# A change to a kernel

A Trainium2 kernel in raw Bass. Each change is traced through the code before it is run; then its result is given, and at the end why.

## The inputs

From the reference program:

~~~python
kernel_name = 'mk_cond_resid_d2_seqx_r2_091e92'
~~~

The reference program's inputs, by name, type and shape:

~~~text
x: float32 [8, 512, 2048]
itok_B_4_50: int32 [8]
itok_B_0_7: int32 [8]
L0_cond_A: float32 [64, 2048, 16]
L0_cond_B: float32 [64, 16, 2048]
L1_cond_W: float32 [2048, 2048]
L1_cond_Wr: float32 [8, 2048]
L1_cond_A: float32 [8, 16, 2048]
L1_cond_B: float32 [8, 2048, 16]
~~~

## The kernel

This version passes the check below. Parts that the changes do not touch are left out, as marked.

~~~python
import concourse.bass as bass
from concourse import mybir
from contextlib import ExitStack
class Count:
    def __init__(self, sem, per, start=0, step=1):
        self.sem, self.per, self.start, self.step = sem, per, start, step
    def after(self, batch, n):
        return (batch * self.per + (self.start + n)) * self.step
def adapted_moe_lora_kernel(nc, x, adapter_ids, language_ids, A0, B0, W, Wr, A, Bm, out):
    f32, f32r, i32, u32 = mybir.dt.float32, mybir.dt.float32r, mybir.dt.int32, mybir.dt.uint32
    ALU = mybir.AluOpType
    ACT = mybir.ActivationFunctionType
    P = 128
    NB, T, D = x.shape
    NAD, _, R = A0.shape
    E = Wr.shape[0]
    LANG_BIAS, SCALING = 5.0, 2.0
    KT = D // P
    TT = T // P
    CW = 512
    NC = D // CW
    OJ = CW // P
    ER = E * R
    NAUX = ER + E
    AW = NAUX + R
    LOW = 256
    PPC = KT + 1
    PIECES = NC * PPC
    RING = 4
    AHEAD = RING - 1
    PAIRS = NC * KT // 2
    WBUF = 4
    XQ = 4
    NXQ = KT // XQ
    assert NB * R == P and ER == P and PIECES % RING == 0 and PAIRS % WBUF == 0 and TT == OJ == 4
    wt_scr = nc.dram_tensor("wt_scr", (NC, KT // 2, P, 2, CW), f32, kind="Internal").ap()
    g_scr = nc.dram_tensor("g_scr", (2, P, D + NAUX), f32, kind="Internal").ap()
    ctx = ExitStack()
    with ctx:
        def sem(name):
            return ctx.enter_context(nc.semaphore(name))
        def sb(name, shape, dt, c=ctx):
            return c.enter_context(nc.sbuf_tensor(name, shape, dt))
        ident = sb("ident", [P, P], f32)
        iota = sb("iota", [P, E], f32)
        bias = sb("bias", [P, NB, E], f32)
        awb = sb("awb", [P, KT, 2, AW], f32r)
        b0t = sb("b0t", [P, KT, P], f32)
        bt = sb("bt", [P, D], f32)
        xst = [sb(f"xst{i}", [P, TT, XQ * P], f32) for i in range(2)]
        w32 = [sb(f"w32_{i}", [P, 2, CW], f32) for i in range(WBUF)]
        wst = sb("wst", [P, RING, CW], f32)
        a0n = wst[:, :, :].rearrange("p a n -> p (a n)").rearrange("p (k n) -> p k n", k=KT)
        d_a0 = sem("d_a0")
        d_x = [sem(f"d_x{i}") for i in range(2)]
        d_raw = [sem(f"d_raw{i}") for i in range(WBUF)]
        x_in = [Count(s, NXQ // 2, step=16) for s in d_x]
        x_v = x.rearrange("b (t p) n -> b p t n", p=P)
        raw_v = W.rearrange("(c j p) (m n) -> c m p j n", c=NC, p=P, n=2 * P)
        def raw_load(e, b, n):
            if n >= WBUF:
                e.wait_ge(c_wt, 2 * (n - WBUF) + 2)
            c, m = divmod(n, KT // 2)
            e.dma_start(raw(n), raw_v[c, m]).then_inc(d_raw[n % WBUF], 16)
        def raw(n):
            return w32[n % WBUF][:, :, :].rearrange("p a n -> p (a n)").rearrange("p (j n) -> p j n", j=OJ)
        s1 = ExitStack()
        with s1:
            an = sb("an", [P, D], f32, s1)
            wrn = sb("wrn", [E, D], f32, s1)
            b0n = sb("b0n", [P, D], f32, s1)
            bn = sb("bn", [P, E, KT, R], f32, s1)
            bnj = sb("bnj", [P, KT, ER], f32, s1)
            ids = sb("ids", [1, NB], i32, s1)
            lid = sb("lid", [P, NB], i32, s1)
            lidf = sb("lidf", [P, NB], f32, s1)
            ioi = sb("ioi", [P, E], i32, s1)
            xp = [s1.enter_context(nc.psum_tensor(f"xp{i}", [P, CW], f32)) for i in range(2)]
            bp = [s1.enter_context(nc.psum_tensor(f"bp{i}", [P, CW], f32)) for i in range(2)]
            d_ids, d_lid, d_a, d_b0, d_bn = (sem(n) for n in ("d_ids", "d_lid", "d_a", "d_b0", "d_bn"))
            c_pool, c_xp, c_xd, c_bp, c_ba, c_b0, c_lang = (
                sem(n) for n in ("c_pool", "c_xp", "c_xd", "c_bp", "c_ba", "c_b0", "c_lang"))
            with nc.Block() as block:
                @block.gpsimd
                def _(e):
                    e.memset(ident[:, :], 0.0).then_inc(c_pool, 1)
                    e.iota(ioi[:, :], pattern=[[1, E]], base=0, channel_multiplier=0).then_inc(c_pool, 1)
                    e.wait_ge(c_pool, 2)
                    e.affine_select(out=ident[:, :], in_=ident[:, :], compare_op=ALU.not_equal, fill=1.0, base=0,
                                    pattern=[[-1, P]], channel_multiplier=1).then_inc(c_pool, 1)
                    e.tensor_copy(iota[:, :], ioi[:, :]).then_inc(c_pool, 1)
                    e.wait_ge(d_bn, 16)
                    for m in range(E):
                        e.tensor_copy(bnj[:, :, m * R:(m + 1) * R], bn[:, m, :, :]).then_inc(c_pool, 1)
                @block.sync
                def _(e):
                    e.dma_start(bn[:, :, :, :], Bm.rearrange("e (p j) r -> p e j r", p=P)).then_inc(d_bn, 16)
                    e.dma_start(an[:, :], A.rearrange("e r d -> (e r) d")).then_inc(d_a, 16)
                    e.dma_start(wrn[:, :], Wr).then_inc(d_a, 16)
                    e.wait_ge(d_a, 32)
                    for q in range(2):
                        e.dma_start(xst[q][:, :, :], x_v[0, :, :, q * XQ * P:(q + 1) * XQ * P]).then_inc(d_x[q], 16)
                    for n in range(WBUF):
                        raw_load(e, 0, n)
                @block.scalar
                def _(e):
                    e.dma_start(ids[:, :], adapter_ids.rearrange("(a n) -> a n", a=1)).then_inc(d_ids, 16)
                    e.dma_start(lid[:, :], language_ids.rearrange("(a n) -> a n", a=1).to_broadcast([P, NB]))\
                     .then_inc(d_lid, 16)
                    e.wait_ge(d_ids, 16)
                    adapter = [e.value_load(ids[0:1, b:b + 1], min_val=0, max_val=NAD - 1) for b in range(NB)]
                    for b, a in enumerate(adapter):
                        e.dma_start(b0n[b * R:(b + 1) * R, :], B0[bass.ds(a, 1), :, :].rearrange("a r d -> (a r) d"))\
                         .then_inc(d_b0, 16)
                    for b, a in enumerate(adapter):
                        e.dma_start(a0n[:, :, b * R:(b + 1) * R],
                                    A0[bass.ds(a, 1), :, :].rearrange("a (k p) r -> p (a k) r", p=P))\
                         .then_inc(d_a0, 16)
                    bt_v = bt[:, :].rearrange("c (p j) -> c j p", j=KT)
                    for q in range(KT // 4):
                        e.wait_ge(c_bp, q + 1)
                        e.copy(bt_v[:, 4 * q:4 * q + 4, :],
                               bp[q % 2][:, :].rearrange("c (j p) -> c j p", j=4)).then_inc(c_ba, 1)
                    for k in range(KT):
                        e.wait_ge(c_xp, k + 1)
                        e.copy(awb[:, k, 0, 0:NAUX], xp[k % 2][:, 0:NAUX])
                        e.copy(b0t[:, k, :], xp[k % 2][:, NAUX:NAUX + P]).then_inc(c_b0, 1)
                    e.wait_ge(c_b0, KT)
                    e.copy(awb[:, :, 0, NAUX:AW], b0t[:, :, 0:R]).then_inc(c_b0, 1)
                @block.vector
                def _(e):
                    e.wait_ge(c_pool, 4)
                    e.wait_ge(d_lid, 16)
                    e.tensor_copy(lidf[:, :], lid[:, :]).then_inc(c_lang, 1)
                    e.wait_ge(c_lang, 1)
                    e.tensor_tensor(out=bias[:, :, :], in0=iota[:, :].unsqueeze(1).to_broadcast([P, NB, E]),
                                    in1=lidf[:, :].unsqueeze(2).to_broadcast([P, NB, E]), op=ALU.is_equal)\
                     .then_inc(c_lang, 1)
                    e.wait_ge(c_lang, 2)
                    e.tensor_scalar(bias[:, :, :], bias[:, :, :], LANG_BIAS, None, ALU.mult).then_inc(c_lang, 1)
                    for k in range(KT):
                        e.wait_ge(c_b0, k + 1)
                        e.tensor_tensor(out=awb[:, k, 1, 0:NAUX], in0=xp[k % 2][:, 0:NAUX],
                                        in1=awb[:, k, 0, 0:NAUX].bitcast(f32), op=ALU.subtract).then_inc(c_xd, 1)
                    e.wait_ge(c_b0, KT + 1)
                    e.tensor_tensor(out=awb[:, :, 1, NAUX:AW], in0=b0t[:, :, 0:R],
                                    in1=awb[:, :, 0, NAUX:AW].bitcast(f32), op=ALU.subtract).then_inc(c_xd, 1)
                @block.tensor
                def _(e):
                    e.wait_ge(c_pool, 4 + E)
                    for q in range(KT // 4):
                        if q >= 2:
                            e.wait_ge(c_ba, q - 1)
                        for j in range(4):
                            last = e.transpose(bp[q % 2][:, j * P:(j + 1) * P], bnj[:, 4 * q + j, :], ident[:, :])
                        last.then_inc(c_bp, 1)
                    e.wait_ge(d_a, 32)
                    e.wait_ge(d_b0, 16 * NB)
                    for k in range(KT):
                        if k >= 2:
                            e.wait_ge(c_xd, k - 1)
                        cols = slice(k * P, (k + 1) * P)
                        e.transpose(xp[k % 2][:, 0:ER], an[:, cols], ident[:, :])
                        e.transpose(xp[k % 2][:, ER:NAUX], wrn[:, cols], ident[0:E, 0:E])
                        e.transpose(xp[k % 2][:, NAUX:NAUX + P], b0n[:, cols], ident[:, :]).then_inc(c_xp, 1)
        xh = sb("xh", [P, KT, T], f32r)
        xl = sb("xl", [P, KT, T], f32r)
        a0h = sb("a0h", [P, KT, P], f32r)
        a0l = sb("a0l", [P, KT, P], f32r)
        gs = sb("gs", [P, 2, CW], f32r)
        gx = sb("gx", [P, 2, NAUX], f32)
        wh = sb("wh", [P, RING, CW], f32r)
        wl = sb("wl", [P, RING, CW], f32r)
        g48 = sb("g48", [P, D + NAUX], f32r)
        st48 = sb("st48", [P, TT, P], f32)
        bxt = sb("bxt", [P, T], f32r)
        aux = sb("aux", [P, TT, AW], f32)
        auxl = sb("auxl", [P, TT, AW], f32)
        lg = sb("lg", [P, TT, E], f32)
        mx = sb("mx", [P, TT, E], f32)
        ix = sb("ix", [P, TT, E], u32)
        ixf = sb("ixf", [P, TT, 2], f32)
        df = sb("df", [P, TT], f32)
        ex = sb("ex", [P, TT], f32)
        den = sb("den", [P, TT], f32)
        rec = sb("rec", [P, TT], f32)
        wt2 = sb("wt2", [P, TT, 2], f32)
        oh = sb("oh", [P, TT, 2, E], f32)
        ohw = sb("ohw", [P, TT, 2, E], f32)
        gate = sb("gate", [P, TT, E], f32)
        hg = auxl[:, :, 0:ER]
        hgh = sb("hgh", [P, T], f32r)
        hgl = sb("hgl", [P, T], f32r)
        ost = [sb(f"ost{t}", [P, CW], f32) for t in range(TT)]
        acc = [ctx.enter_context(nc.psum_tensor(f"acc{t}", [P, CW], f32)) for t in range(TT)]
        pa = ctx.enter_context(nc.psum_tensor("pa", [P, TT, CW], f32))
        GB, WB, XB = 1, 2, 3
        c_wt, c_diag, c_wc, c_a0, c_gx, c_gm, c_gh, c_gl, d_gs, d_g48 = (
            sem(n) for n in ("c_wt", "c_diag", "c_wc", "c_a0", "c_gx", "c_gm", "c_gh", "c_gl", "d_gs", "d_g48"))
        d_wst = [sem(f"d_wst{i}") for i in range(2)]
        s_w = [sem(f"s_w{i}") for i in range(WBUF)]
        s_o = [sem(f"s_o{t}") for t in range(TT)]
        s_g = sem("s_g")
        s_z = sem("s_z")
        w_in = [Count(s, PAIRS // WBUF, -(PAIRS // WBUF), step=16) for s in s_w]
        o_out = [Count(s, NC, 1, step=16) for s in s_o]
        g_in = Count(s_g, 3, -3, step=16)
        made_hi = Count(sem("s_wh"), PIECES)
        made_lo = Count(sem("s_wl"), PIECES)
        used = Count(sem("s_pe"), PIECES, AHEAD + 1)
        summed = Count(sem("s_acc"), NC * TT)
        ev_act = Count(sem("s_eva"), NC * TT // 2, 2)
        ev_dve = Count(sem("s_evd"), NC * TT // 2, 2)
        x_tp = Count(sem("s_tp"), KT)
        x_hi = Count(sem("s_xh"), KT)
        x_lo = Count(sem("s_xl"), KT)
        aux_pe = Count(sem("s_aux"), 4)
        aux_act = Count(sem("s_axa"), 6)
        aux_dve = Count(sem("s_axd"), 13 + 2 * TT)
        b0_act = Count(sem("s_b0a"), 1)
        b0_dve = Count(sem("s_b0d"), 1, 1)
        def chunk_tile(c, t):
            return TT // 2 * c + t // 2 + 1
        class Steps:
            def __init__(self):
                self.queues = {n: [] for n in ("pe", "act", "dve", "sp")}
            def add(self, engine, step, *args):
                self.queues[engine].append((step, args))
            def run(self, engine, e, b):
                for step, args in self.queues[engine]:
                    step(e, b, *args)
        G_ROWS = ((0, 0), (R, 0), (2 * R, 1))
        def first(b):
            return isinstance(b, int) and b == 0
        def x_bank(b, k):
            return WB if first(b) and k % 2 == 0 else XB
        def x_load(e, b, q):
            if q >= 2 or not first(b):
                e.wait_ge(x_tp.sem, x_tp.after(b, (q - 1) * XQ))
            e.dma_start(xst[q % 2][:, :, :],
                        x_v[bass.ds(b, 1), :, :, q * XQ * P:(q + 1) * XQ * P].rearrange("a p t n -> p (a t) n"))\
             .then_inc(x_in[q % 2].sem, 16)
        def x_transpose(e, b, k):
            q = k // XQ
            if k % XQ == 0:
                e.wait_ge(x_in[q % 2].sem, x_in[q % 2].after(b, q // 2 + 1))
            ahead = 2 if first(b) else 1
            if k >= ahead or not first(b):
                e.wait_ge(x_lo.sem, x_lo.after(b, k + 1 - ahead))
            for t in range(TT):
                last = e.transpose(pa[:, x_bank(b, k), t * P:(t + 1) * P], xst[q % 2][:, t, k % XQ * P:(k % XQ + 1) * P],
                                   ident[:, :])
            last.then_inc(x_tp.sem, 1)
        def x_split_hi(e, b, k):
            e.wait_ge(x_tp.sem, x_tp.after(b, k + 1))
            e.copy(xh[:, k, :], pa[:, x_bank(b, k), :]).then_inc(x_hi.sem, 1)
        def x_split_lo(e, b, k):
            e.wait_ge(x_hi.sem, x_hi.after(b, k + 1))
            e.tensor_tensor(out=xl[:, k, :], in0=pa[:, x_bank(b, k), :], in1=xh[:, k, :].bitcast(f32),
                            op=ALU.subtract).then_inc(x_lo.sem, 1)
        def x_block(s, k, shift):
            for engine, step in (("pe", x_transpose), ("act", x_split_hi), ("dve", x_split_lo)):
                s.add(engine, lambda e, b, k, step=step: step(e, b + shift, k), k)
        def w_load(e, b, n):
            c, kk = divmod(n % PAIRS, KT // 2)
            gone = n - WBUF
            if first(b):
                e.wait_ge(c_wt, 2 * gone + 2)
                e.wait_ge(d_wst[n % 2], 16 * (n % PAIRS // 2 + 1))
            else:
                pieces = gone // (KT // 2) * PPC + gone % (KT // 2) * 2 + 2
                e.wait_ge(made_lo.sem, made_lo.after(b, pieces))
            e.dma_start(w32[n % WBUF][:, :, :], wt_scr[c, kk]).then_inc(w_in[n % WBUF].sem, 16)
        def w_source(b, c, k):
            if k == KT:
                return bt[:, c * CW:(c + 1) * CW]
            return wst[:, k % RING, :] if first(b) else w32[k // 2 % WBUF][:, k % 2, :]
        def w_split_hi(e, b, c, k):
            i = c * PPC + k
            if k < KT and first(b):
                e.wait_ge(c_wc, c * KT + k + 1)
            elif k < KT and k % 2 == 0:
                n = c * KT // 2 + k // 2
                e.wait_ge(w_in[n % WBUF].sem, w_in[n % WBUF].after(b, n // WBUF + 1))
            e.wait_ge(used.sem, used.after(b, i + 1 - RING))
            e.copy(wh[:, i % RING, :], w_source(b, c, k)).then_inc(made_hi.sem, 1)
        def w_split_lo(e, b, c, k):
            i = c * PPC + k
            e.wait_ge(made_hi.sem, made_hi.after(b, i + 1))
            e.tensor_tensor(out=wl[:, i % RING, :], in0=w_source(b, c, k), in1=wh[:, i % RING, :].bitcast(f32),
                            op=ALU.subtract).then_inc(made_lo.sem, 1)
        def add_identity(e, b, c, k):
            j, n = k - OJ * c, (c * KT + k) // 2
            if 0 <= j < OJ:
                e.wait_ge(d_raw[n % WBUF], 16 * (n // WBUF + 1))
                block = raw(n)[:, j, k % 2 * P:(k % 2 + 1) * P]
                e.tensor_tensor(out=block, in0=block, in1=ident[:, :], op=ALU.add).then_inc(c_diag, 1)
        def w_transpose(e, b, c, k):
            w, n = c * KT + k, (c * KT + k) // 2
            if k % 2 == 0:
                e.wait_ge(d_raw[n % WBUF], 16 * (n // WBUF + 1))
            if 0 <= k - OJ * c < OJ:
                e.wait_ge(c_diag, k + 1)
            if w == RING:
                e.wait_ge(aux_dve.sem, aux_dve.after(b, 1))
            if w:
                e.wait_ge(c_wc, w)
            else:
                e.wait_ge(x_lo.sem, x_lo.after(0, KT))
            for j in range(OJ):
                last = e.transpose(pa[:, WB, j * P:(j + 1) * P], raw(n)[:, j, k % 2 * P:(k % 2 + 1) * P], ident[:, :])
            last.then_inc(c_wt, 1)
        def w_copy(e, b, c, k):
            w = c * KT + k
            e.wait_ge(c_wt, w + 1)
            if w >= RING:
                e.wait_ge(d_wst[w // 2 % 2], 16 * (w // 4))
                e.wait_ge(made_lo.sem, (w - RING) // KT * PPC + (w - RING) % KT + 1)
            else:
                e.wait_ge(c_a0, 2)
            e.copy(wst[:, k % RING, :], pa[:, WB, :]).then_inc(c_wc, 1)
        def w_store(e, b, n):
            c, m = divmod(n, KT // 2)
            e.wait_ge(c_wc, 2 * n + 2)
            e.dma_start(wt_scr[c, m], wst[:, n % 2 * 2:n % 2 * 2 + 2, :]).then_inc(d_wst[n % 2], 16)
        def a0_hi(e, b):
            e.wait_ge(d_a0, 16 * NB)
            e.copy(a0h[:, :, :], a0n).then_inc(c_a0, 1)
        def a0_lo(e, b):
            e.wait_ge(c_a0, 1)
            e.tensor_tensor(out=a0l[:, :, :], in0=a0n, in1=a0h[:, :, :].bitcast(f32), op=ALU.subtract)\
             .then_inc(c_a0, 1)
        def g_aux(e, b):
            e.wait_ge(c_a0, 2)
            for k in range(KT):
                for s, w in enumerate((a0h, a0l)):
                    last = e.matmul(pa[:, GB, 0:2 * AW], w[:, k, :], awb[:, k, :, :].rearrange("p s n -> p (s n)"),
                                    start=k + s == 0, stop=k == KT - 1 and s == 1)
            last.then_inc(c_gm, 1)
        def g_aux_lo(e, b):
            e.wait_ge(c_gm, 1)
            e.copy(gx[:, 1, :], pa[:, GB, AW:AW + NAUX]).then_inc(c_gx, 1)
        def g_aux_sum(e, b):
            e.wait_ge(c_gx, 1)
            e.tensor_tensor(out=gx[:, 0, :], in0=pa[:, GB, 0:NAUX], in1=gx[:, 1, :], op=ALU.add).then_inc(c_gx, 1)
        def g_products(e, b, c, k):
            i = c * PPC + k
            if k == 0:
                e.wait_ge(c_gl, c + 1)
            e.wait_ge(made_lo.sem, made_lo.after(b, i + 1))
            s = i % RING
            e.matmul(pa[:, GB, :], a0h[:, k, :], wh[:, s, :], start=k == 0, stop=False)
            e.matmul(pa[:, GB, :], a0h[:, k, :], wl[:, s, :], start=False, stop=False)
            last = e.matmul(pa[:, GB, :], a0l[:, k, :], wh[:, s, :], start=False, stop=k == KT - 1)
            if k == KT - 1:
                last.then_inc(c_gm, 1)
        def g_round(r):
            return (pa[:, GB, :], CW, (r - 1) * CW) if r else (gx[:, 0, :], NAUX, D)
        def g_hi(e, b, r):
            source, n, _ = g_round(r)
            e.wait_ge(c_gm, r + 1) if r else e.wait_ge(c_gx, 2)
            if r:
                e.wait_ge(d_gs, 32 * r)
                e.wait_ge(d_g48, 48 * r)
            e.copy(gs[:, 0, 0:n], source).then_inc(c_gh, 1)
        def g_lo(e, b, r):
            source, n, _ = g_round(r)
            e.wait_ge(c_gh, r + 1)
            e.tensor_tensor(out=gs[:, 1, 0:n], in0=source, in1=gs[:, 0, 0:n].bitcast(f32), op=ALU.subtract)\
             .then_inc(c_gl, 1)
        def g_out(e, b, r):
            _, n, at = g_round(r)
            e.wait_ge(c_gl, r + 1)
            for row, part in G_ROWS:
                e.dma_start(g48[row:row + R, at:at + n].bitcast(f32), gs[0:R, part, 0:n].bitcast(f32))\
                 .then_inc(d_g48, 16)
            for part in range(2):
                e.dma_start(g_scr[part, :, at:at + n], gs[:, part, 0:n].bitcast(f32)).then_inc(d_gs, 16)
        def scratch_done(e, b):
            e.wait_ge(d_gs, 32 * (NC + 1))
            for s in d_wst:
                e.wait_ge(s, 16 * PAIRS // 2)
        def three_products(e, o, h, l, s, start):
            e.matmul(o, h, wh[:, s, :], start=start, stop=False)
            e.matmul(o, h, wl[:, s, :], start=False, stop=False)
            return e.matmul(o, l, wh[:, s, :], start=False, stop=False)
        def products(e, b, c, k):
            i = c * PPC + k
            if first(b) and k < KT:
                g_products(e, b, c, k)
            e.wait_ge(made_lo.sem, made_lo.after(b, i + 1))
            if k == KT and c == 0:
                e.wait_ge(aux_dve.sem, aux_dve.after(b, aux_dve.per))
            for t in range(TT):
                toks = slice(t * P, (t + 1) * P)
                if k == 0:
                    ev = (ev_dve, ev_act)[t % 2]
                    e.wait_ge(ev.sem, ev.after(b, chunk_tile(c - 1, t)))
                if k < KT:
                    last = three_products(e, acc[t][:, :], xh[:, k, toks], xl[:, k, toks], i % RING, k == 0)
                else:
                    last = three_products(e, acc[t][:, :], hgh[:, toks], hgl[:, toks], i % RING, False)
                if t == TT - 1:
                    last.then_inc(used.sem, 1)
                if k == KT:
                    if first(b) and t == 0:
                        e.wait_ge(d_g48, 48 * (c + 2))
                    e.matmul(acc[t][:, :], bxt[:, toks], g48[:, c * CW:(c + 1) * CW], start=False, stop=True)\
                     .then_inc(summed.sem, 1)
        def evacuate(e, b, c, t):
            e.wait_ge(summed.sem, summed.after(b, c * TT + t + 1))
            e.wait_ge(o_out[t].sem, o_out[t].after(b, c))
            if t % 2:
                e.copy(ost[t][:, :], acc[t][:, :]).then_inc(ev_act.sem, 1)
            else:
                e.tensor_copy(ost[t][:, :], acc[t][:, :]).then_inc(ev_dve.sem, 1)
        def store(e, b, c, t):
            ev = (ev_dve, ev_act)[t % 2]
            e.wait_ge(ev.sem, ev.after(b, chunk_tile(c, t)))
            e.dma_start(out[bass.ds(b, 1), t * P:(t + 1) * P, c * CW:(c + 1) * CW].rearrange("a p n -> p (a n)"),
                        ost[t][:, :]).then_inc(o_out[t].sem, 16)
        def g_load(e, b):
            e.wait_ge(summed.sem, summed.after(b, 0))
            for row, part in G_ROWS:
                e.dma_start(g48[row:row + R, :].bitcast(f32), g_scr[part, bass.ds(b * R, R), :]).then_inc(s_g, 16)
        def aux_sums(e, b):
            e.wait_ge(b0_dve.sem, b0_dve.after(b, 0))
            for t in range(TT):
                toks = slice(t * P, (t + 1) * P)
                if first(b) and t == GB:
                    e.wait_ge(c_gx, 2)
                if first(b) and t == WB:
                    e.wait_ge(c_wc, RING)
                for k in range(KT):
                    if t == 0:
                        e.wait_ge(x_lo.sem, x_lo.after(b, k + 1))
                    passes = [(xh, 2 * AW), (xl, LOW)]
                    for m, (w, n) in enumerate(passes if k < KT - 1 else passes[::-1]):
                        last = e.matmul(pa[:, t, 0:n], w[:, k, toks],
                                        awb[:, k, :, :].rearrange("p s n -> p (s n)")[:, 0:n],
                                        start=k + m == 0, stop=k == KT - 1 and m == 1)
            last.then_inc(aux_pe.sem, 1)
        def wait_aux(e, b, pe=0, act=0, dve=0):
            for count, n in ((aux_pe, pe), (aux_act, act), (aux_dve, dve)):
                if n:
                    e.wait_ge(count.sem, count.after(b, n))
        def act_1(e, b):
            wait_aux(e, b, pe=1)
            e.copy(auxl[:, :, :], pa[:, :, AW:2 * AW]).then_inc(aux_act.sem, 1)
        def dve_1(e, b):
            wait_aux(e, b, act=1)
            e.tensor_tensor(out=aux[:, :, :], in0=pa[:, :, 0:AW], in1=auxl[:, :, :], op=ALU.add)\
             .then_inc(aux_dve.sem, 1)
        def act_2(e, b):
            wait_aux(e, b, dve=1)
            e.copy(st48[:, :, 0:R].bitcast(f32r), aux[:, :, NAUX:AW]).then_inc(aux_act.sem, 1)
            e.copy(st48[:, :, 2 * R:3 * R].bitcast(f32r), aux[:, :, NAUX:AW]).then_inc(aux_act.sem, 1)
        def dve_2(e, b):
            wait_aux(e, b, act=2)
            e.tensor_tensor(out=st48[:, :, R:2 * R], in0=aux[:, :, NAUX:AW], in1=st48[:, :, 0:R], op=ALU.subtract)\
             .then_inc(aux_dve.sem, 1)
        def pe_2(e, b):
            wait_aux(e, b, act=3, dve=2)
            for t in range(TT):
                last = e.transpose(pa[:, 0, t * P:(t + 1) * P], st48[:, t, :], ident[:, :])
            last.then_inc(aux_pe.sem, 1)
        def act_3(e, b):
            wait_aux(e, b, pe=2)
            e.copy(bxt[:, :], pa[:, 0, :]).then_inc(aux_act.sem, 1)
        def pe_3(e, b):
            wait_aux(e, b, act=4)
            if first(b):
                e.wait_ge(d_g48, 48)
            else:
                e.wait_ge(s_g, g_in.after(b, 3))
            for t in range(TT):
                last = e.matmul(pa[:, t // 2 * XB, t % 2 * NAUX:(t % 2 + 1) * NAUX], bxt[:, t * P:(t + 1) * P], g48[:, D:D + NAUX], start=True, stop=True)
            last.then_inc(aux_pe.sem, 1)
# ... lines 479 to 497 left out
        def act_4(e, b):
            wait_aux(e, b, dve=6 + TT)
            e.activation(ex[:, :], df[:, :], ACT.Exp).then_inc(aux_act.sem, 1)
# ... lines 501 to 530 left out
        def pe_4(e, b):
            wait_aux(e, b, dve=N5)
            for t in range(TT):
                last = e.transpose(pa[:, 0, t * P:(t + 1) * P], hg[:, t, :], ident[:, :])
            last.then_inc(aux_pe.sem, 1)
        def act_5(e, b):
            wait_aux(e, b, pe=4)
            e.copy(hgh[:, :], pa[:, 0, :]).then_inc(aux_act.sem, 1)
        def dve_6(e, b):
            wait_aux(e, b, act=6)
            e.tensor_tensor(out=hgl[:, :], in0=pa[:, 0, :], in1=hgh[:, :].bitcast(f32), op=ALU.subtract)\
             .then_inc(aux_dve.sem, 1)
        aux_dve.per = N5 + 1
        def next_b0_hi(e, b):
            wait_aux(e, b, pe=1)
            e.copy(awb[:, :, 0, NAUX:AW], b0t[:, :, bass.ds((b + 1) * R, R)]).then_inc(b0_act.sem, 1)
        def next_b0_lo(e, b):
            e.wait_ge(b0_act.sem, b0_act.after(b, 1))
            e.tensor_tensor(out=awb[:, :, 1, NAUX:AW], in0=b0t[:, :, bass.ds((b + 1) * R, R)],
                            in1=awb[:, :, 0, NAUX:AW].bitcast(f32), op=ALU.subtract).then_inc(b0_dve.sem, 1)
        AUX_AT = {1: (("pe", pe_2), ("act", act_3)),
# ... lines 552 to 556 left out
        def make(s, i):
            if i < PIECES and pieces[i][1] < KT:
                c, k = pieces[i]
                s.add("pe", w_transpose, c, k)
                s.add("act", w_copy, c, k)
                if k % 2:
                    n = (c * KT + k) // 2
                    if n + WBUF < PAIRS:
                        s.add("sp", raw_load, n + WBUF)
                    s.add("sp", w_store, n)
        def split(s, i, zero, more):
            if i < PIECES:
                c, k = pieces[i]
                s.add("act", w_split_hi, c, k)
                s.add("dve", w_split_lo, c, k)
                n = (c * KT + k) // 2
                if k < KT and k % 2 and (n + WBUF >= PAIRS if zero else more or n + WBUF < PAIRS):
                    s.add("sp", w_load, n + WBUF)
        def batch(zero=False, more=True):
            s = Steps()
            if zero:
                for i in range(RING):
                    make(s, i)
                s.add("pe", g_aux)
                for engine, step in (("act", g_aux_lo), ("dve", g_aux_sum)):
                    s.add(engine, step)
                for engine, step in (("act", g_hi), ("dve", g_lo), ("sp", g_out)):
                    s.add(engine, step, 0)
            for i in range(AHEAD):
                split(s, i, zero, more)
            s.add("pe", aux_sums)
            for engine, step in (("act", act_1), ("dve", dve_1), ("act", act_2), ("dve", dve_2)):
                s.add(engine, step)
            for i, (c, k) in enumerate(pieces):
                if zero:
                    make(s, i + RING)
                    if i + RING + 2 < PIECES and pieces[i + RING + 2][1] < KT:
                        s.add("dve", add_identity, *pieces[i + RING + 2])
                split(s, i + AHEAD, zero, more)
                s.add("pe", products, c, k)
                if zero and k == KT - 1:
                    for engine, step in (("act", g_hi), ("dve", g_lo), ("sp", g_out)):
                        s.add(engine, step, c + 1)
                if c == 0:
                    for engine, step in AUX_AT.get(k, ()):
                        s.add(engine, step)
                if more and c == 1 and k == 0:
                    s.add("act", next_b0_hi)
                    s.add("dve", next_b0_lo)
                    for q in range(2):
                        s.add("act", lambda e, b, q: x_load(e, b + 1, q), q)
                if more and c == NC - 1 and k < KT:
                    x_block(s, k, 1)
                    if k % XQ == XQ - 1 and k // XQ + 2 < NXQ:
                        s.add("act", lambda e, b, q: x_load(e, b + 1, q), k // XQ + 2)
                if k == KT:
                    for t in range(TT):
                        s.add(("dve", "act")[t % 2], evacuate, c, t)
                    for t in range(TT):
                        s.add("sp", store, c, t)
            if zero:
                s.add("sp", scratch_done)
            if more:
                s.add("sp", lambda e, b: g_load(e, b + 1))
            return s
        start = Steps()
        for k in range(KT):
            x_block(start, k, 0)
            if k % XQ == XQ - 1 and k // XQ + 2 < NXQ:
                start.add("act", x_load, k // XQ + 2)
            if k == KT // 2:
                start.add("act", a0_hi)
                start.add("dve", a0_lo)
        for k in range(RING + 2):
            start.add("dve", add_identity, 0, k)
        zeroth, body, final = batch(zero=True), batch(), batch(more=False)
        def run(engine, e):
            start.run(engine, e, 0)
            zeroth.run(engine, e, 0)
            with e.Fori(1, NB - 1) as b:
                body.run(engine, e, b)
            final.run(engine, e, NB - 1)
        def begin(e, *counts):
            for count in counts:
                e.sem_inc(count.sem, count.start * count.step)
        with nc.Block() as block:
            @block.gpsimd
            def _(e):
                e.memset(g48[:, :].bitcast(f32), 0.0).then_inc(s_z, 1)
                e.memset(st48[:, :, :], 0.0).then_inc(s_z, 1)
            @block.sync
            def _(e):
                e.wait_ge(s_z, 2)
                begin(e, *o_out)
                run("sp", e)
                for t in range(TT):
                    e.wait_ge(o_out[t].sem, o_out[t].after(NB, 0))
            @block.scalar
            def _(e):
                e.wait_ge(s_z, 2)
                begin(e, ev_act)
                run("act", e)
            @block.vector
            def _(e):
                e.wait_ge(s_z, 2)
                begin(e, ev_dve, b0_dve)
                run("dve", e)
            @block.tensor
            def _(e):
                e.wait_ge(s_z, 2)
                begin(e, used)
                run("pe", e)
_INS = ["x", "itok_B_4_50", "itok_B_0_7", "L0_cond_A", "L0_cond_B", "L1_cond_W", "L1_cond_Wr", "L1_cond_A", "L1_cond_B"]
_OUTS = [((8, 512, 2048), "float32")]
def kernel(**inputs):
# ... lines 672 to 676 left out
    arrays, args = {}, []
    for name in _INS:
        a = _np.ascontiguousarray(inputs[name])
        arrays[f"in_{name}_dram"] = a
        args.append(nc.dram_tensor(f"in_{name}_dram", a.shape, _mybir.dt.from_np(a.dtype), kind="ExternalInput").ap())
    for i, (shape, dtype) in enumerate(_OUTS):
        dt = _mybir.dt.from_np(_np.dtype(dtype))
        args.append(nc.dram_tensor(f"out_{i}_dram", shape, dt, kind="ExternalOutput").ap())
# ... lines 685 to 688 left out
~~~

## The check

Each version is built for the chip and then run in the instruction-level simulator with its race detector on. The run must end, and the outputs must be finite and agree with the reference within bounds. A version can fail by a data race, a semaphore race, a deadlock, NaN or inf, wrong values, a read of memory that it has not written, or a refusal by the build. The simulator fills memory that was never written with NaN and refuses most reads of bytes that still belong to an earlier tile.

## Change 1, to the kernel above

~~~diff
--- before.py
+++ after.py
@@ -64,22 +64,104 @@
             e.dma_start(raw(n), raw_v[c, m]).then_inc(d_raw[n % WBUF], 16)
         def raw(n):
             return w32[n % WBUF][:, :, :].rearrange("p a n -> p (a n)").rearrange("p (j n) -> p j n", j=OJ)
+        pa = ctx.enter_context(nc.psum_tensor("pa", [P, TT, CW], f32))
+        GB, WB, XB = 1, 2, 3
+        xh = sb("xh", [P, KT, T], f32r)
+        xl = sb("xl", [P, KT, T], f32r)
+        ost = sb("ost", [P, TT, CW], f32)
+        x_tp = Count(sem("s_tp"), KT)
+        x_hi = Count(sem("s_xh"), KT)
+        x_lo = Count(sem("s_xl"), KT)
+        d_bn = sem("d_bn")
+        bn = ost[:, :, :].rearrange("p t n -> p (t n)").rearrange("p (j n) -> p j n", j=KT)
+        class Steps:
+            def __init__(self):
+                self.queues = {n: [] for n in ("pe", "act", "dve", "sp")}
+            def add(self, engine, step, *args):
+                self.queues[engine].append((step, args))
+            def run(self, engine, e, b):
+                for step, args in self.queues[engine]:
+                    step(e, b, *args)
+        G_ROWS = ((0, 0), (R, 0), (2 * R, 1))
+        def first(b):
+            return isinstance(b, int) and b == 0
+        def x_bank(b, k):
+            return WB if first(b) and k % 2 == 0 else XB
+        def x_load(e, b, q):
+            if q >= 2 or not first(b):
+                e.wait_ge(x_tp.sem, x_tp.after(b, (q - 1) * XQ))
+            e.dma_start(xst[q % 2][:, :, :],
+                        x_v[bass.ds(b, 1), :, :, q * XQ * P:(q + 1) * XQ * P].rearrange("a p t n -> p (a t) n"))\
+             .then_inc(x_in[q % 2].sem, 16)
+        def x_transpose(e, b, k):
+            q = k // XQ
+            if k % XQ == 0:
+                e.wait_ge(x_in[q % 2].sem, x_in[q % 2].after(b, q // 2 + 1))
+            ahead = 2 if first(b) else 1
+            if k >= ahead or not first(b):
+                e.wait_ge(x_lo.sem, x_lo.after(b, k + 1 - ahead))
+            for t in range(TT):
+                last = e.transpose(pa[:, x_bank(b, k), t * P:(t + 1) * P], xst[q % 2][:, t, k % XQ * P:(k % XQ + 1) * P],
+                                   ident[:, :])
+            last.then_inc(x_tp.sem, 1)
+        def x_split_hi(e, b, k):
+            e.wait_ge(x_tp.sem, x_tp.after(b, k + 1))
+            e.copy(xh[:, k, :], pa[:, x_bank(b, k), :]).then_inc(x_hi.sem, 1)
+        def x_split_lo(e, b, k):
+            e.wait_ge(x_hi.sem, x_hi.after(b, k + 1))
+            e.tensor_tensor(out=xl[:, k, :], in0=pa[:, x_bank(b, k), :], in1=xh[:, k, :].bitcast(f32),
+                            op=ALU.subtract).then_inc(x_lo.sem, 1)
+        def x_block(s, k, shift):
+            for engine, step in (("pe", x_transpose), ("act", x_split_hi), ("dve", x_split_lo)):
+                s.add(engine, lambda e, b, k, step=step: step(e, b + shift, k), k)
         s1 = ExitStack()
         with s1:
             an = sb("an", [P, D], f32, s1)
             wrn = sb("wrn", [E, D], f32, s1)
             b0n = sb("b0n", [P, D], f32, s1)
-            bn = sb("bn", [P, E, KT, R], f32, s1)
-            bnj = sb("bnj", [P, KT, ER], f32, s1)
             ids = sb("ids", [1, NB], i32, s1)
             lid = sb("lid", [P, NB], i32, s1)
             lidf = sb("lidf", [P, NB], f32, s1)
             ioi = sb("ioi", [P, E], i32, s1)
             xp = [s1.enter_context(nc.psum_tensor(f"xp{i}", [P, CW], f32)) for i in range(2)]
-            bp = [s1.enter_context(nc.psum_tensor(f"bp{i}", [P, CW], f32)) for i in range(2)]
-            d_ids, d_lid, d_a, d_b0, d_bn = (sem(n) for n in ("d_ids", "d_lid", "d_a", "d_b0", "d_bn"))
-            c_pool, c_xp, c_xd, c_bp, c_ba, c_b0, c_lang = (
-                sem(n) for n in ("c_pool", "c_xp", "c_xd", "c_bp", "c_ba", "c_b0", "c_lang"))
+            d_ids, d_lid, d_a, d_b0 = (sem(n) for n in ("d_ids", "d_lid", "d_a", "d_b0"))
+            c_pool, c_xp, c_xd, c_b0, c_lang = (sem(n) for n in ("c_pool", "c_xp", "c_xd", "c_b0", "c_lang"))
+            def w_small_transpose(e, b, k):
+                if k == 0:
+                    e.wait_ge(d_a, 32)
+                    e.wait_ge(d_b0, 16 * NB)
+                if k >= 2:
+                    e.wait_ge(c_xd, k - 1)
+                cols = slice(k * P, (k + 1) * P)
+                e.transpose(xp[k % 2][:, 0:ER], an[:, cols], ident[:, :])
+                e.transpose(xp[k % 2][:, ER:NAUX], wrn[:, cols], ident[0:E, 0:E])
+                e.transpose(xp[k % 2][:, NAUX:NAUX + P], b0n[:, cols], ident[:, :]).then_inc(c_xp, 1)
+            def w_small_hi(e, b, k):
+                e.wait_ge(c_xp, k + 1)
+                e.copy(awb[:, k, 0, 0:NAUX], xp[k % 2][:, 0:NAUX])
+                e.copy(b0t[:, k, :], xp[k % 2][:, NAUX:NAUX + P]).then_inc(c_b0, 1)
+            def w_small_lo(e, b, k):
+                e.wait_ge(c_b0, k + 1)
+                e.tensor_tensor(out=awb[:, k, 1, 0:NAUX], in0=xp[k % 2][:, 0:NAUX],
+                                in1=awb[:, k, 0, 0:NAUX].bitcast(f32), op=ALU.subtract).then_inc(c_xd, 1)
+            def small_block(s, k):
+                for engine, step in (("pe", w_small_transpose), ("act", w_small_hi), ("dve", w_small_lo)):
+                    s.add(engine, step, k)
+            def a0_load(e, b):
+                for b, a in enumerate(adapter):
+                    e.dma_start(a0n[:, :, b * R:(b + 1) * R],
+                                A0[bass.ds(a, 1), :, :].rearrange("a (k p) r -> p (a k) r", p=P)).then_inc(d_a0, 16)
+            adapter = []
+            start = Steps()
+            for k in range(KT):
+                if k >= KT // 2:
+                    small_block(start, 2 * k - KT)
+                    small_block(start, 2 * k - KT + 1)
+                x_block(start, k, 0)
+                if k % XQ == XQ - 1 and k // XQ + 2 < NXQ:
+                    start.add("act", x_load, k // XQ + 2)
+                if k == XQ * (NXQ - 2):
+                    start.add("act", a0_load)
             with nc.Block() as block:
                 @block.gpsimd
                 def _(e):
@@ -89,42 +171,29 @@
                     e.affine_select(out=ident[:, :], in_=ident[:, :], compare_op=ALU.not_equal, fill=1.0, base=0,
                                     pattern=[[-1, P]], channel_multiplier=1).then_inc(c_pool, 1)
                     e.tensor_copy(iota[:, :], ioi[:, :]).then_inc(c_pool, 1)
-                    e.wait_ge(d_bn, 16)
-                    for m in range(E):
-                        e.tensor_copy(bnj[:, :, m * R:(m + 1) * R], bn[:, m, :, :]).then_inc(c_pool, 1)
                 @block.sync
                 def _(e):
-                    e.dma_start(bn[:, :, :, :], Bm.rearrange("e (p j) r -> p e j r", p=P)).then_inc(d_bn, 16)
                     e.dma_start(an[:, :], A.rearrange("e r d -> (e r) d")).then_inc(d_a, 16)
                     e.dma_start(wrn[:, :], Wr).then_inc(d_a, 16)
-                    e.wait_ge(d_a, 32)
                     for q in range(2):
                         e.dma_start(xst[q][:, :, :], x_v[0, :, :, q * XQ * P:(q + 1) * XQ * P]).then_inc(d_x[q], 16)
                     for n in range(WBUF):
                         raw_load(e, 0, n)
+                    e.wait_ge(x_tp.sem, KT)
+                    for m in range(E):
+                        e.dma_start(bn[:, :, m * R:(m + 1) * R], Bm[m].rearrange("(p j) r -> p j r", p=P))\
+                         .then_inc(d_bn, 16)
                 @block.scalar
                 def _(e):
                     e.dma_start(ids[:, :], adapter_ids.rearrange("(a n) -> a n", a=1)).then_inc(d_ids, 16)
                     e.dma_start(lid[:, :], language_ids.rearrange("(a n) -> a n", a=1).to_broadcast([P, NB]))\
                      .then_inc(d_lid, 16)
                     e.wait_ge(d_ids, 16)
-                    adapter = [e.value_load(ids[0:1, b:b + 1], min_val=0, max_val=NAD - 1) for b in range(NB)]
+                    adapter.extend(e.value_load(ids[0:1, b:b + 1], min_val=0, max_val=NAD - 1) for b in range(NB))
                     for b, a in enumerate(adapter):
                         e.dma_start(b0n[b * R:(b + 1) * R, :], B0[bass.ds(a, 1), :, :].rearrange("a r d -> (a r) d"))\
                          .then_inc(d_b0, 16)
-                    for b, a in enumerate(adapter):
-                        e.dma_start(a0n[:, :, b * R:(b + 1) * R],
-                                    A0[bass.ds(a, 1), :, :].rearrange("a (k p) r -> p (a k) r", p=P))\
-                         .then_inc(d_a0, 16)
-                    bt_v = bt[:, :].rearrange("c (p j) -> c j p", j=KT)
-                    for q in range(KT // 4):
-                        e.wait_ge(c_bp, q + 1)
-                        e.copy(bt_v[:, 4 * q:4 * q + 4, :],
-                               bp[q % 2][:, :].rearrange("c (j p) -> c j p", j=4)).then_inc(c_ba, 1)
-                    for k in range(KT):
-                        e.wait_ge(c_xp, k + 1)
-                        e.copy(awb[:, k, 0, 0:NAUX], xp[k % 2][:, 0:NAUX])
-                        e.copy(b0t[:, k, :], xp[k % 2][:, NAUX:NAUX + P]).then_inc(c_b0, 1)
+                    start.run("act", e, 0)
                     e.wait_ge(c_b0, KT)
                     e.copy(awb[:, :, 0, NAUX:AW], b0t[:, :, 0:R]).then_inc(c_b0, 1)
                 @block.vector
@@ -138,33 +207,14 @@
                      .then_inc(c_lang, 1)
                     e.wait_ge(c_lang, 2)
                     e.tensor_scalar(bias[:, :, :], bias[:, :, :], LANG_BIAS, None, ALU.mult).then_inc(c_lang, 1)
-                    for k in range(KT):
-                        e.wait_ge(c_b0, k + 1)
-                        e.tensor_tensor(out=awb[:, k, 1, 0:NAUX], in0=xp[k % 2][:, 0:NAUX],
-                                        in1=awb[:, k, 0, 0:NAUX].bitcast(f32), op=ALU.subtract).then_inc(c_xd, 1)
+                    start.run("dve", e, 0)
                     e.wait_ge(c_b0, KT + 1)
                     e.tensor_tensor(out=awb[:, :, 1, NAUX:AW], in0=b0t[:, :, 0:R],
                                     in1=awb[:, :, 0, NAUX:AW].bitcast(f32), op=ALU.subtract).then_inc(c_xd, 1)
                 @block.tensor
                 def _(e):
-                    e.wait_ge(c_pool, 4 + E)
-                    for q in range(KT // 4):
-                        if q >= 2:
-                            e.wait_ge(c_ba, q - 1)
-                        for j in range(4):
-                            last = e.transpose(bp[q % 2][:, j * P:(j + 1) * P], bnj[:, 4 * q + j, :], ident[:, :])
-                        last.then_inc(c_bp, 1)
-                    e.wait_ge(d_a, 32)
-                    e.wait_ge(d_b0, 16 * NB)
-                    for k in range(KT):
-                        if k >= 2:
-                            e.wait_ge(c_xd, k - 1)
-                        cols = slice(k * P, (k + 1) * P)
-                        e.transpose(xp[k % 2][:, 0:ER], an[:, cols], ident[:, :])
-                        e.transpose(xp[k % 2][:, ER:NAUX], wrn[:, cols], ident[0:E, 0:E])
-                        e.transpose(xp[k % 2][:, NAUX:NAUX + P], b0n[:, cols], ident[:, :]).then_inc(c_xp, 1)
-        xh = sb("xh", [P, KT, T], f32r)
-        xl = sb("xl", [P, KT, T], f32r)
+                    e.wait_ge(c_pool, 3)
+                    start.run("pe", e, 0)
         a0h = sb("a0h", [P, KT, P], f32r)
         a0l = sb("a0l", [P, KT, P], f32r)
         gs = sb("gs", [P, 2, CW], f32r)
@@ -191,12 +241,10 @@
         hg = auxl[:, :, 0:ER]
         hgh = sb("hgh", [P, T], f32r)
         hgl = sb("hgl", [P, T], f32r)
-        ost = [sb(f"ost{t}", [P, CW], f32) for t in range(TT)]
         acc = [ctx.enter_context(nc.psum_tensor(f"acc{t}", [P, CW], f32)) for t in range(TT)]
-        pa = ctx.enter_context(nc.psum_tensor("pa", [P, TT, CW], f32))
-        GB, WB, XB = 1, 2, 3
         c_wt, c_diag, c_wc, c_a0, c_gx, c_gm, c_gh, c_gl, d_gs, d_g48 = (
             sem(n) for n in ("c_wt", "c_diag", "c_wc", "c_a0", "c_gx", "c_gm", "c_gh", "c_gl", "d_gs", "d_g48"))
+        c_bt = sem("c_bt")
         d_wst = [sem(f"d_wst{i}") for i in range(2)]
         s_w = [sem(f"s_w{i}") for i in range(WBUF)]
         s_o = [sem(f"s_o{t}") for t in range(TT)]
@@ -211,9 +259,6 @@
         summed = Count(sem("s_acc"), NC * TT)
         ev_act = Count(sem("s_eva"), NC * TT // 2, 2)
         ev_dve = Count(sem("s_evd"), NC * TT // 2, 2)
-        x_tp = Count(sem("s_tp"), KT)
-        x_hi = Count(sem("s_xh"), KT)
-        x_lo = Count(sem("s_xl"), KT)
         aux_pe = Count(sem("s_aux"), 4)
         aux_act = Count(sem("s_axa"), 6)
         aux_dve = Count(sem("s_axd"), 13 + 2 * TT)
@@ -221,46 +266,6 @@
         b0_dve = Count(sem("s_b0d"), 1, 1)
         def chunk_tile(c, t):
             return TT // 2 * c + t // 2 + 1
-        class Steps:
-            def __init__(self):
-                self.queues = {n: [] for n in ("pe", "act", "dve", "sp")}
-            def add(self, engine, step, *args):
-                self.queues[engine].append((step, args))
-            def run(self, engine, e, b):
-                for step, args in self.queues[engine]:
-                    step(e, b, *args)
-        G_ROWS = ((0, 0), (R, 0), (2 * R, 1))
-        def first(b):
-            return isinstance(b, int) and b == 0
-        def x_bank(b, k):
-            return WB if first(b) and k % 2 == 0 else XB
-        def x_load(e, b, q):
-            if q >= 2 or not first(b):
-                e.wait_ge(x_tp.sem, x_tp.after(b, (q - 1) * XQ))
-            e.dma_start(xst[q % 2][:, :, :],
-                        x_v[bass.ds(b, 1), :, :, q * XQ * P:(q + 1) * XQ * P].rearrange("a p t n -> p (a t) n"))\
-             .then_inc(x_in[q % 2].sem, 16)
-        def x_transpose(e, b, k):
-            q = k // XQ
-            if k % XQ == 0:
-                e.wait_ge(x_in[q % 2].sem, x_in[q % 2].after(b, q // 2 + 1))
-            ahead = 2 if first(b) else 1
-            if k >= ahead or not first(b):
-                e.wait_ge(x_lo.sem, x_lo.after(b, k + 1 - ahead))
-            for t in range(TT):
-                last = e.transpose(pa[:, x_bank(b, k), t * P:(t + 1) * P], xst[q % 2][:, t, k % XQ * P:(k % XQ + 1) * P],
-                                   ident[:, :])
-            last.then_inc(x_tp.sem, 1)
-        def x_split_hi(e, b, k):
-            e.wait_ge(x_tp.sem, x_tp.after(b, k + 1))
-            e.copy(xh[:, k, :], pa[:, x_bank(b, k), :]).then_inc(x_hi.sem, 1)
-        def x_split_lo(e, b, k):
-            e.wait_ge(x_hi.sem, x_hi.after(b, k + 1))
-            e.tensor_tensor(out=xl[:, k, :], in0=pa[:, x_bank(b, k), :], in1=xh[:, k, :].bitcast(f32),
-                            op=ALU.subtract).then_inc(x_lo.sem, 1)
-        def x_block(s, k, shift):
-            for engine, step in (("pe", x_transpose), ("act", x_split_hi), ("dve", x_split_lo)):
-                s.add(engine, lambda e, b, k, step=step: step(e, b + shift, k), k)
         def w_load(e, b, n):
             c, kk = divmod(n % PAIRS, KT // 2)
             gone = n - WBUF
@@ -279,6 +284,8 @@
             i = c * PPC + k
             if k < KT and first(b):
                 e.wait_ge(c_wc, c * KT + k + 1)
+            elif k == KT and first(b):
+                e.wait_ge(c_bt, KT // 2)
             elif k < KT and k % 2 == 0:
                 n = c * KT // 2 + k // 2
                 e.wait_ge(w_in[n % WBUF].sem, w_in[n % WBUF].after(b, n // WBUF + 1))
@@ -376,6 +383,19 @@
                  .then_inc(d_g48, 16)
             for part in range(2):
                 e.dma_start(g_scr[part, :, at:at + n], gs[:, part, 0:n].bitcast(f32)).then_inc(d_gs, 16)
+        def bt_transpose(e, b, q):
+            if q == 0:
+                e.wait_ge(d_bn, 16 * E)
+                wait_aux(e, b, dve=4)
+            else:
+                e.wait_ge(c_bt, 2 * q)
+            for j in range(4):
+                last = e.transpose(pa[:, XB, j * P:(j + 1) * P], bn[:, 4 * q + j, :], ident[:, :])
+            last.then_inc(c_bt, 1)
+        def bt_copy(e, b, q):
+            e.wait_ge(c_bt, 2 * q + 1)
+            e.copy(bt[:, :].rearrange("c (p j) -> c j p", j=KT)[:, 4 * q:4 * q + 4, :],
+                   pa[:, XB, :].rearrange("c (j p) -> c j p", j=4)).then_inc(c_bt, 1)
         def scratch_done(e, b):
             e.wait_ge(d_gs, 32 * (NC + 1))
             for s in d_wst:
@@ -386,8 +406,10 @@
             return e.matmul(o, l, wh[:, s, :], start=False, stop=False)
         def products(e, b, c, k):
             i = c * PPC + k
-            if first(b) and k < KT:
-                g_products(e, b, c, k)
+            if first(b) and k == 0:
+                g_products(e, b, c, 0)
+            if first(b) and k + 1 < KT:
+                g_products(e, b, c, k + 1)
             e.wait_ge(made_lo.sem, made_lo.after(b, i + 1))
             if k == KT and c == 0:
                 e.wait_ge(aux_dve.sem, aux_dve.after(b, aux_dve.per))
@@ -411,14 +433,14 @@
             e.wait_ge(summed.sem, summed.after(b, c * TT + t + 1))
             e.wait_ge(o_out[t].sem, o_out[t].after(b, c))
             if t % 2:
-                e.copy(ost[t][:, :], acc[t][:, :]).then_inc(ev_act.sem, 1)
+                e.copy(ost[:, t, :], acc[t][:, :]).then_inc(ev_act.sem, 1)
             else:
-                e.tensor_copy(ost[t][:, :], acc[t][:, :]).then_inc(ev_dve.sem, 1)
+                e.tensor_copy(ost[:, t, :], acc[t][:, :]).then_inc(ev_dve.sem, 1)
         def store(e, b, c, t):
             ev = (ev_dve, ev_act)[t % 2]
             e.wait_ge(ev.sem, ev.after(b, chunk_tile(c, t)))
             e.dma_start(out[bass.ds(b, 1), t * P:(t + 1) * P, c * CW:(c + 1) * CW].rearrange("a p n -> p (a n)"),
-                        ost[t][:, :]).then_inc(o_out[t].sem, 16)
+                        ost[:, t, :]).then_inc(o_out[t].sem, 16)
         def g_load(e, b):
             e.wait_ge(summed.sem, summed.after(b, 0))
             for row, part in G_ROWS:
@@ -594,7 +616,10 @@
                         s.add("dve", add_identity, *pieces[i + RING + 2])
                 split(s, i + AHEAD, zero, more)
                 s.add("pe", products, c, k)
-                if zero and k == KT - 1:
+                if zero and c == 0 and 8 <= k < 8 + KT // 4:
+                    s.add("pe", bt_transpose, k - 8)
+                    s.add("act", bt_copy, k - 8)
+                if zero and k == KT - 2:
                     for engine, step in (("act", g_hi), ("dve", g_lo), ("sp", g_out)):
                         s.add(engine, step, c + 1)
                 if c == 0:
@@ -620,13 +645,8 @@
                 s.add("sp", lambda e, b: g_load(e, b + 1))
             return s
         start = Steps()
-        for k in range(KT):
-            x_block(start, k, 0)
-            if k % XQ == XQ - 1 and k // XQ + 2 < NXQ:
-                start.add("act", x_load, k // XQ + 2)
-            if k == KT // 2:
-                start.add("act", a0_hi)
-                start.add("dve", a0_lo)
+        start.add("act", a0_hi)
+        start.add("dve", a0_lo)
         for k in range(RING + 2):
             start.add("dve", add_identity, 0, k)
         zeroth, body, final = batch(zero=True), batch(), batch(more=False)
@@ -658,12 +678,10 @@
                 run("act", e)
             @block.vector
             def _(e):
-                e.wait_ge(s_z, 2)
                 begin(e, ev_dve, b0_dve)
                 run("dve", e)
             @block.tensor
             def _(e):
-                e.wait_ge(s_z, 2)
                 begin(e, used)
                 run("pe", e)
 _INS = ["x", "itok_B_4_50", "itok_B_0_7", "L0_cond_A", "L0_cond_B", "L1_cond_W", "L1_cond_Wr", "L1_cond_A", "L1_cond_B"]
~~~

### Trace

1. Hunks in order.
 - `pa`, `xh`, `xl`, one `ost` [P,4,512], `x_tp/x_hi/x_lo`, `d_bn`, `Steps` and the x steps move ahead of `s1`. `bn` becomes a view of `ost`.
 - `bnj`, `bp`, `c_bp`, `c_ba` go. `w_small_*`, `a0_load` and a first `start` list appear.
 - Block 1: the gpsimd copies, the `d_a` wait on sync and the B transposes go. Eight `bn` loads are added. PE waits `c_pool` 3.
 - Old `xh`, `xl`, `ost`, `pa` and x-step definitions go, and `c_bt` is new.
 - `w_split_hi` waits `c_bt` 8 at k == KT in batch 0.
 - `bt_transpose`/`bt_copy` are new, on bank XB=3.
 - `products` runs `g_products` one piece ahead. `g_hi/g_lo/g_out` are queued at k = 14.
 - Evacuate and store use `ost[:, t, :]`.
 - The second `start` keeps `a0_hi`, `a0_lo`, `add_identity`. DVE and PE lose `wait_ge(s_z, 2)`.

2. Space. Constants: KT=16, TT=4, NC=4, NAUX=136, AW=152, PIECES=68. SBUF held through block 1: ident 512, iota 32, bias 256, awb 19456, b0t 8192, bt 8192, xst 16384, w32 16384, wst 8192 = 77600. Adding xh/xl 65536 and ost 8192 gives 151328. s1 adds an, wrn, b0n 24576 and small items: about 176000, below about 208 KiB. Block 2: 151328 plus a0h/a0l 16384, gs 4096, gx 1088, wh/wl 16384, g48 8736, st48 2048, bxt 2048, aux/auxl 4864, hgh/hgl 4096 = 211072, plus about 1216 of small tensors = 212288. That is within 1 KiB of the limit. The set of bytes is what it was, since four 2048-byte `ost` tiles became one of 8192, so nothing grew. PSUM: pa 4 + xp 2 = 6 banks, then pa 4 + acc 4 = 8.

3. Can block 1 lose ident? PE waits `c_pool` 3. Increments are memset, iota, then (after wait 2) affine_select, tensor_copy. Could the copy supply the third? The Trainium skill (GPSIMD engine) has each core serve instructions in order and an instruction complete only when all eight cores are done. The copy therefore cannot complete before the select, and 3 means ident is ready.

4. First `start` list. k=0..7: x blocks, with `x_load` 2 after k=3 (waits x_tp 4) and `x_load` 3 after k=7 (waits x_tp 8). x_transpose(8) waits d_x[0] >= (0+2)*16=32, and the second load is issued only after the first was consumed, so the semaphore is unambiguous. k=8: small 0, small 1, x 8, then `a0_load`. k=15: small 14, 15, x 15. PE, ACT and DVE share this order. small(2) on PE waits `c_xd` 1, met by lo(0), queued behind hi(0). x_transpose(8) waits x_lo 7. No wait points forward.

5. Banks in block 1. xp[k%2] is rewritten after `wait_ge(c_xd, k - 1)`, and lo(k-2) itself followed `c_b0` from ACT's second read. Banks 2 and 3 alternate with x_lo(k-2) waited. `adapter` is filled by `adapter.extend` before `start.run("act")`, so `a0_load` loops over 8 entries and `d_a0` reaches 128. `a0n` aliases wst, which no other step in block 1 touches.

6. Removed `wait_ge(d_a, 32)` on sync: it guarded no later access there. PE still waits 32 and `d_b0` 128 at small 0, before its first read of an, wrn and b0n.

7. `bn` layout. The loads put B[m, p*16+j, r] at bn[p, j, m*16+r], the value `bnj` held. Each row view is [128,128], and `bt_copy` writes bt[c, p*16+j] as before. The eight loads give 16*E=128, waited whole. They may outlive block 1, but `ost` belongs to `ctx`, so its bytes are not reassigned.

8. When is `ost` overwritten? Evacuate(0, t) waits `summed`, whose PE matmul follows bt_transpose(3) in the same queue. The TensorE page says matmuls complete in program order. The `c_bt` 8 wait on ACT also precedes piece 16, so the bn reads are over.

9. `c_bt` by hand. q=0: PE waits aux, inc to 1; ACT waits 1, inc to 2. q=1: PE waits 2, inc to 3; ACT 4. q=3: PE waits 6, inc to 7; ACT 8. `wait_ge(c_bt, KT // 2)` is 8. Piece 16 is split at i=13, and bt_copy is queued at i=8..11, earlier on ACT. DVE reads bt after made_hi. Later batches reuse bt behind that completed wait.

10. Bank 3 at k=8..11. Other users: aux_sums t=3, pe_3 for t=2,3 (`t // 2 * XB`), and x blocks at c=3. The x blocks come after bt_copy through made_lo 17. For pe_3's readers, bt_transpose waits aux_dve 4. dve_1 gives 1 and dve_2 gives 2, so 3 and 4 fall in left-out dve_3. Does a reader of bank 3 remain after count 4? Two sums, one per bank, would fit counts 3 and 4, but the lines are unseen. If pe_3 sat after k=8 in the PE queue the wait would hang; AUX_AT is mostly left out, with pe_2 at k=1. The printed lines show no fault here.

11. `products` ahead. Piece i now waits made_lo i+2. ACT and DVE have split(i+3) queued before products(i). w_split_hi(i+1) waits used 4+(i+2-4)=i+2, that is products up to i-3. No dependence on products(i). Slot (i+1)%4 is released only by products(i+1), after both reads.

12. First trip: g_products(0,0) waits c_gl 1, and w_transpose w=4 ahead of it waits aux_dve 1, so dve_1 has finished bank 1. Last: products(c,14) issues g_products 15, which increments c_gm to c+2; g_hi(c+1) waits r+1=c+2. products(c,15) adds none. The next chunk's k=0 waits c_gl c+2, after g_lo(c+1) read bank 1.

13. Queues at i=14: ACT runs w_copy(w=17), split_hi(17) (used 18 = 4+14, met by products 0..13), then g_hi. PE runs w_transpose(17), then products(14). SP runs raw_load(12), waiting c_wt 18, w_store(8), waiting c_wc 18, then g_out. All sit ahead of what they feed, and products(c,16) waits d_g48 48*(c+2).

14. Removed s_z waits. st48: ACT waits s_z before act_2, DVE writes after aux_act 2, PE reads after act 3. g48: SP waits s_z, loads it, and PE waits d_g48 48 in pe_3. DVE and PE touch neither memset buffer without such a chain. `begin` increments do not need s_z.

15. Weighing. The riskiest new access is bt_transpose into bank 3, closed by `wait_aux(e, b, dve=4)` as far as the printed lines reach; the `ost`/bn alias is closed by `summed`. No certain fault was found. The forecast is a pass, with the residual doubt on the left-out dve_3 and AUX_AT.

Verdict before the run: it passes the check (chance of passing: 82 in 100).

### Result

The version passed the check.

## Why change 1 passed

A near version deadlocked:

~~~text
DeadlockException: Deadlock detected!
simulate(): machine quiescent with 47 timeline(s) still parked — deadlock:
  core 0 I-1241: parked on SemWait { wait: SyncWait { sync_type: semaphore, id: 130, ant_name: Some("c_bt"), wait_mode: sem_ge_imm, wait_value: Some(8), wait_reg: None }, receive_overhead_ns: 4 }
  core 0 I-2486: parked on SemWait { wait: SyncWait { sync_type: semaphore, id: 143, ant_name: Some("s_wh"), wait_mode: sem_ge_imm, wait_value: Some(17), wait_reg: None }, receive_overhead_ns: 7 }
[cut]
~~~

From that version to this one:

~~~diff
--- before.py
+++ after.py
@@ -387,4 +387,5 @@
             if q == 0:
                 e.wait_ge(d_bn, 16 * E)
+                wait_aux(e, b, dve=4)
             else:
                 e.wait_ge(c_bt, 2 * q)
@@ -616,7 +617,7 @@
                 split(s, i + AHEAD, zero, more)
                 s.add("pe", products, c, k)
-                if zero and c == 0 and 10 <= k < 10 + KT // 4:
-                    s.add("pe", bt_transpose, k - 10)
-                    s.add("act", bt_copy, k - 10)
+                if zero and c == 0 and 8 <= k < 8 + KT // 4:
+                    s.add("pe", bt_transpose, k - 8)
+                    s.add("act", bt_copy, k - 8)
                 if zero and k == KT - 2:
                     for engine, step in (("act", g_hi), ("dve", g_lo), ("sp", g_out)):
~~~

The easiest place to break is the new wait on ACT. In batch 0, `w_split_hi` at k == KT stops on `e.wait_ge(c_bt, KT // 2)`, that is 8. Only the fourth `bt_copy`, on the same ACT queue, brings `c_bt` to 8. Piece 16 is split by `split(s, i + AHEAD, zero, more)` at i = 13, and in the loop body that line stands before the line that queues `bt_copy`.

The line that keeps it right is `if zero and c == 0 and 8 <= k < 8 + KT // 4:`. It queues the four copies at k = 8, 9, 10 and 11, all ahead of the split at 13.

The near version used `10 <= k < 10 + KT // 4`. Its last copy was queued at k = 13, behind that split in the same body. ACT stopped at the wait for 8 while the increment to 8 stood behind it in program order. The message shows this: I-1241 parked on `c_bt` at 8. I-2486, parked on `s_wh` at 17, is likely DVE's `w_split_lo` for piece 16, which needs the `made_hi` increment that ACT never reached.

The rule comes from the code and from the ScalarE queue being strict FIFO in the Trainium skill: an increment behind a wait on one queue cannot satisfy it.

On a chip. No chip run of this version is shown, and a pass in the simulator leaves that open.

The trace in hindsight. The forecast was right. Step 9 decided it: piece 16 is split at i=13, `bt_copy` is queued at i=8..11, and `c_bt` reaches 8. Step 10 rested on left-out lines, since aux_dve counts 3 and 4 lie in dve_3 and the place of pe_3 in AUX_AT is not printed. The pass settles in the simulator that `wait_aux(e, b, dve=4)` does not hang and that no race was found on bank 3. The near space total of step 2 also built.

To carry over. When a change adds a wait to a step that is queued several pieces ahead, find the loop trip that queues that step and check that every increment produced on the same engine is queued earlier, counting the order of lines inside one loop body.
